# A change to a kernel

A Trainium2 kernel in Tile for eight cores. Each change is traced through the code before it is run; then its result is given, and at the end why.

## The inputs

From the reference program:

~~~python
kernel_name = 'mk_prb_d1_jaxref_r4_431418'
~~~

The reference program's inputs, by name, type and shape, before any split over the cores:

~~~text
L0_attn_hidden_states: bfloat16 [8, 512, 512]
L0_attn_w_q: bfloat16 [512, 512]
L0_attn_w_kv: bfloat16 [64, 512]
L0_attn_w_proj: bfloat16 [512, 512]
L0_attn_b_proj: bfloat16 [512]
L0_ffn_gate_w: bfloat16 [32, 512]
L0_ffn_gate_bias: bfloat16 [32]
L0_ffn_fc1_w: bfloat16 [256, 512]
L0_ffn_fc2_w: bfloat16 [512, 256]
L0_ffn_w1: bfloat16 [32, 256, 256]
L0_ffn_w2: bfloat16 [32, 256, 256]
L0_ffn_shared_up_w: bfloat16 [1024, 512]
L0_ffn_shared_down_w: bfloat16 [512, 1024]
~~~

## The kernel

This version passes the check below.

~~~python
import numpy as np
import ml_dtypes
import concourse.tile as tile
import concourse.bass as bass
from concourse import mybir
from concourse.dve_ops import TENSOR_MUL_SAT, TENSOR_TENSOR_REDUCE_ADD_MIN
from concourse.libnrt import (PhysicalAddress, get_dma_mask_from_physical,
                              logical_to_physical_core_id)
F32 = mybir.dt.float32
BF = mybir.dt.bfloat16
FP16 = mybir.dt.float16
U16 = mybir.dt.uint16
U32 = mybir.dt.uint32
I32 = mybir.dt.int32
AF = mybir.ActivationFunctionType
ALU = mybir.AluOpType
AX = mybir.AxisListType
NBF = ml_dtypes.bfloat16
def input_shard_spec():
    return {"L0_attn_hidden_states": (("core_a", "core_b", "hbm"), None, None)}
def _tables():
    d = 32
    inv = 1.0 / 10000.0 ** (np.arange(0, d, 2, dtype=np.float32) / d)
    t = np.arange(512, dtype=np.float32)
    fr = np.einsum("i,j->ij", t, inv)
    fr = np.concatenate([fr, fr], -1)
    sb = (np.arange(0, d, 2, dtype=np.float32) + 0.4 * d) / (1.4 * d)
    pw = (t - 256) / 128
    sc = sb[None, :] ** pw[:, None]
    sc = np.concatenate([sc, sc], -1)
    sgn = np.concatenate([-np.ones(16), np.ones(16)])[None, :]
    cq, sq = np.cos(fr) * sc, np.sin(fr) * sc * sgn
    ck, sk = np.cos(fr) / sc / 32, np.sin(fr) / sc / 32 * sgn
    tb = np.stack([cq, sq, ck, sk], 1)
    return np.ascontiguousarray(
        tb.reshape(4, 128, 4, 32).transpose(1, 0, 2, 3)).astype(np.float32)
def kernel(tc, ins, outs):
    nc = tc.nc
    x = ins["L0_attn_hidden_states"][0]
    W = {k[3:]: v for k, v in ins.items()}
    of = outs[0].rearrange("b s f -> (b s) f")
    E = mybir.EngineType
    p_ = np.arange(128)
    cb = np.zeros((128, 768), np.float32)
    cb[:, 0:128] = np.eye(128)
    cb[:, 128:256] = p_[:, None] < p_[None, :]
    cb[:, 640:768] = np.triu(np.full((128, 128), -1e30), 1)
    ch = np.zeros((128, 184), np.float16)
    ch[:, 0:16] = np.arange(16)
    ch[:, 16:48] = np.arange(32) - 32
    ch[:, 48:176] = (p_[:, None] % 16 == p_[None, :] % 16)
    ch[:, 176:184] = (p_[:, None] // 16 == np.arange(8)[None, :])
    tb_ = _tables().reshape(128, 512).astype(NBF)
    c16_d = nc.inline_tensor(np.concatenate([cb.astype(NBF).view(np.uint16), tb_.view(np.uint16),
                                             ch.view(np.uint16)], 1), "c16_c")
    cf = np.zeros((128, 4 + 512), np.float32)
    cf[:, 0:4] = p_[:, None] + 128 * np.arange(4)[None, :]
    cf[:, 4:] = _tables().reshape(128, 512)
    cf_d = nc.inline_tensor(cf, "cf_c")
    with tc.sbuf_pool(name="s", bufs=1) as sp, tc.psum_pool(name="pa", bufs=1) as pa:
        def T(shape, dt, name, bufs=1, tag=None):
            return sp.tile(shape, dt, name=name, bufs=bufs, tag=tag or name)
        def PS(name, shape=(128, 512), dt=F32, tag="mm", bufs=None, pool=pa):
            bufs = bufs or {"mm": 2}.get(tag, 1)
            return pool.tile(list(shape), dt, name=name, tag=tag, bufs=bufs)
        man = tc.manual_schedule(engines={E.PE, E.Activation, E.DVE, E.SP, E.Pool})
        man.__enter__()
        def tload(dst, src):
            return nc.sync.dma_start_transpose(out=dst, in_=src)
        def loadT(name, src, cols, **kw):
            t = T([128, cols // 128, src.shape[0]], BF, name, **kw)
            tload(t[:], src)
            return t
        xs = T([128, 4, 512], BF, "xs")
        for b in range(4):
            (nc.sync if b < 2 else nc.scalar).dma_start(out=xs[:, b, :], in_=x[b * 128:(b + 1) * 128, :])
        gT = loadT("gT", W["ffn_gate_w"][:, :], 512)
        xT = loadT("xT", x, 512, tag="b4")
        cct = T([128, 1464], U16, "cct")
        nc.sync.dma_start(out=cct[:], in_=c16_d[:, :])
        cbt = cct[:, 0:768].bitcast(BF)
        tabh = cct[:, 768:1280].bitcast(BF).rearrange("p (b k d) -> p b k d", b=4, k=4)
        cht = cct[:, 1280:1464].bitcast(FP16)
        idn, tri = cbt[:, 0:128], cbt[:, 128:256]
        gbias = T([128, 32], BF, "gbias")
        nc.scalar.dma_start(out=gbias[:],
                            in_=W["ffn_gate_bias"].rearrange("(o e) -> o e", o=1).broadcast_to([128, 32]))
        ones = T([128, 128], BF, "ones")
        nc.vector.memset(ones[:], 1.0)
        warm = T([128, 1], F32, "warm")
        nc.vector.memset(warm[:], 1.0)
        epst = T([128, 2], F32, "epst")
        nc.vector.memset(epst[:, 0:1], 1e-5)
        nc.vector.memset(epst[:, 1:2], 1e-30)
        nc.scalar.preload_act_table_set("natural_log_exp_and_others")
        wkvT = loadT("wkvT", W["attn_w_kv"][:, :], 512)
        cft = T([128, 516], F32, "cft")
        nc.sync.dma_start(out=cft[:], in_=cf_d[:, :])
        tab = cft[:, 4:516].rearrange("p (b k d) -> p b k d", b=4, k=4)
        wqT = loadT("wqT", W["attn_w_q"][:, :], 512)
        fc1T = loadT("fc1T", W["ffn_fc1_w"][:, :], 512)
        upT = loadT("upT", W["ffn_shared_up_w"][:, :], 512)
        w1f = W["ffn_w1"].rearrange("e i l -> (e i) l")
        w2f = W["ffn_w2"].rearrange("e l i -> (e l) i")
        w1T = [[T([128, 2, 1024], BF, f"w1T{g}{i}") for i in range(2)] for g in range(4)]
        w2T = [[T([128, 2, 1024], BF, f"w2T{g}{i}") for i in range(2)] for g in range(4)]
        downT = T([128, 8, 512], BF, "downT", 1, "upT")
        projT = T([128, 4, 512], BF, "projT")
        fc2T = T([128, 2, 512], BF, "fc2T", 1, "fc1T")
        bpr = T([128, 512], BF, "bpr")
        def wload():
            for g in range(4):
                for i in range(2):
                    r0 = g * 2048 + i * 1024
                    yield tload(w1T[g][i][:], w1f[r0:r0 + 1024, :])
                    yield tload(w2T[g][i][:], w2f[r0:r0 + 1024, :])
                if g == 1:
                    yield nc.sync.dma_start(out=bpr[0:1, :], in_=W["attn_b_proj"].rearrange("(o e) -> o e", o=1))
                    yield tload(downT[:, 0:4, :], W["ffn_shared_down_w"][:, 0:512])
                    yield tload(downT[:, 4:8, :], W["ffn_shared_down_w"][:, 512:1024])
            yield tload(projT[:], W["attn_w_proj"][:, :])
            yield tload(fc2T[:], W["ffn_fc2_w"][:, :])
        wl = wload()
        def wnext(n):
            for _ in range(n):
                next(wl, None)
        wnext(3)
        gsc = T([128, 4, 8], F32, "gsc")
        nc.gpsimd.memset(gsc[:], -1e30)
        g2 = T([128, 4, 8], F32, "g2")
        nc.gpsimd.memset(g2[:], 3e38)
        idx = T([128, 136], U16, "idx")
        nc.gpsimd.memset(idx[:, 128:136], 0)
        idw = T([128, 40], U16, "idw")
        nc.gpsimd.memset(idw[:, 32:40], 0)
        sw = T([128, 2, 4, 128], BF, "sw")
        nc.gpsimd.memset(sw[:], 0.0)
        swT = T([128, 512, 2], BF, "swT")
        cidx = T([128, 4, 40], U16, "cidx")
        nc.gpsimd.memset(cidx[:], 0)
        vaug = T([128, 4, 33], BF, "vaug")
        nc.gpsimd.memset(vaug[:, :, 32:33], 1.0)
        nc.gpsimd.memset(bpr[:], 0.0)
        yg = [T([128, 516, 2], BF, f"yg{g}") for g in range(4)]
        for g in range(4):
            nc.gpsimd.memset(yg[g][:], 0.0)
        st = T([128, 4, 6], F32, "st")
        mv = T([128, 4, 2], F32, "mv")
        rs = T([128, 4], F32, "rs")
        xn = T([128, 4, 512], BF, "xn", 1, "xnon")
        xnT = T([128, 4, 512], BF, "xnT")
        for b in range(4):
            nc.vector.bn_stats(out=st[:, b, :], in_=xs[:, b, :])
            nc.vector.bn_aggr(out=mv[:, b, :], in_=st[:, b, :])
        nc.scalar.activation(rs[:], mv[:, :, 1], AF.Ln, bias=epst[:, 0:1])
        nc.scalar.activation(rs[:], rs[:], AF.Exp, scale=-0.5)
        pb1_cm = tc.psum_pool(name="pb1", bufs=1)
        pb1 = pb1_cm.__enter__()
        GA = lambda name, shape, dt=F32: PS(name, shape, dt, tag="ga", bufs=2, pool=pb1)
        pg = GA("pg", (128, 5, 32))
        for c in range(4):
            nc.tensor.matmul(pg[:, 4, :], lhsT=ones[:], rhs=gT[:, c, :], start=(c == 0), stop=False,
                             skip_group_check=True)
        for b in range(4):
            for c in range(4):
                nc.tensor.matmul(pg[:, b, :], lhsT=xT[:, c, b * 128:(b + 1) * 128], rhs=gT[:, c, :],
                                 start=False, stop=(b == 3 and c == 3), skip_group_check=True)
        bce = lambda ap: ap.unsqueeze(2).broadcast_to([128, 4, 32])
        lg = T([128, 4, 32], F32, "lg")
        gs = T([128, 32], F32, "gs")
        tmp = T([128, 4, 32], F32, "tmpg")
        sg = T([128, 4, 32], F32, "sg")
        def normv(b):
            nc.vector.tensor_scalar(xn[:, b, :], xs[:, b, :], mv[:, b, 0:1], rs[:, b:b + 1],
                                    op0=ALU.subtract, op1=ALU.mult)
        def norm(b):
            if b < 2:
                normv(b)
            pt = PS(f"xt{b}", (128, 4, 128), BF, tag="q", bufs=2, pool=pb1)
            for c in range(4):
                nc.tensor.transpose(pt[:, c, :], xn[:, b, c * 128:(c + 1) * 128], idn)
            return pt
        xt = {}
        for b in range(2):
            xt[b] = norm(b)
        for b in (2, 3):
            normv(b)
        nc.vector.tensor_copy(gs[:], pg[:, 4, :])
        nc.vector.tensor_tensor(tmp[:], gs[:].unsqueeze(1).broadcast_to([128, 4, 32]), bce(mv[:, :, 0]), ALU.mult)
        nc.vector.tensor_tensor(lg[:], pg[:, 0:4, :], tmp[:], ALU.subtract)
        nc.vector.tensor_tensor(lg[:], lg[:], bce(rs[:]), ALU.mult)
        nc.scalar.activation(sg[:], lg[:], AF.Exp, scale=-1.0)
        for b in range(4):
            if b > 1:
                xt[b] = norm(b)
            nc.scalar.copy(xnT[:, :, b * 128:(b + 1) * 128], xt[b][:])
        nc.vector.tensor_scalar(sg[:], sg[:], 1.0, None, op0=ALU.add)
        nc.vector.reciprocal(sg[:], sg[:])
        sb = T([128, 4, 32], F32, "sb")
        nc.vector.tensor_tensor(sb[:], sg[:], gbias[:].unsqueeze(1).broadcast_to([128, 4, 32]), ALU.add)
        hs = T([128, 8, 512], BF, "hs")
        def up(i, tag):
            p = PS(f"up{i}", tag=tag, pool=pa if tag != "pp" else psp)
            for c in range(4):
                nc.tensor.matmul(p[:], lhsT=upT[:, c, i * 128:(i + 1) * 128], rhs=xnT[:, c, :],
                                 start=(c == 0), stop=(c == 3))
            nc.scalar.activation(hs[:, i, :], p[:], AF.Relu)
        def sq(i, dve):
            if dve:
                nc.vector.tensor_tensor(hs[:, i, :], hs[:, i, :], hs[:, i, :], ALU.mult)
            else:
                nc.scalar.activation(hs[:, i, :], hs[:, i, :], AF.Square)
        pk = PS("pk", (128, 4, 64), tag="mm")
        for b in range(4):
            for c in range(4):
                nc.tensor.matmul(pk[:, b, :], lhsT=xnT[:, c, b * 128:(b + 1) * 128], rhs=wkvT[:, c, :],
                                 start=(b == 0 and c == 0), stop=(b == 3 and c == 3), skip_group_check=True)
        kf = T([128, 4, 32], F32, "kf")
        nc.scalar.copy(kf[:], pk[:, :, 0:32])
        nc.scalar.copy(vaug[:, :, 0:32], pk[:, :, 32:64])
        pq, qf = {}, {}
        def qproj(b):
            pq[b] = PS(f"pq{b}", tag="q", pool=pb1, bufs=2)
            for c in range(4):
                nc.tensor.matmul(pq[b][:], lhsT=xnT[:, c, b * 128:(b + 1) * 128], rhs=wqT[:, c, :],
                                 start=(c == 0), stop=(c == 3))
            tag = "pb" if b in (0, 3) else "pT"
            qf[b] = T([128, 16, 32], BF if b < 3 else F32, f"qf{b}", {"pb": 2, "pT": 3}[tag], tag)
            nc.scalar.copy(qf[b][:].rearrange("p h d -> p (h d)"), pq[b][:])
        qproj(0)
        t8 = T([128, 16, 8], F32, "t8")
        for i in range(16):
            nc.vector.max(t8[:, i, :], sb[:, i // 4, (i % 4) * 8:(i % 4) * 8 + 8])
        t8v = t8[:].rearrange("p (b g) k -> p b g k", b=4)
        nc.vector.tensor_tensor(gsc[:, :, 0:4], t8v[:, :, :, 0], t8v[:, :, :, 1], ALU.add)
        g8 = T([128, 4, 8], F32, "g8")
        for b in range(4):
            nc.vector.max(g8[:, b, :], gsc[:, b, :])
        nc.vector.tensor_copy(g2[:, :, 0:2], g8[:, :, 0:2])
        gm = T([128, 4, 8], F32, "gm")
        for b in range(4):
            nc.vector.match_replace(gm[:, b, :], g2[:, b, :], gsc[:, b, :], -2e30)
        sel = T([128, 4, 4], BF, "sel")
        nc.vector.tensor_scalar(sel[:], gm[:, :, 0:4], -2e30, None, op0=ALU.is_equal)
        pr = GA("pr", (128, 5, 4))
        nc.tensor.matmul(pr[:, 0:4, :], lhsT=tri, rhs=sel[:], start=True, stop=False, skip_group_check=True)
        for b in range(3):
            nc.tensor.matmul(pr[:, b + 1:4, :], lhsT=ones[:],
                             rhs=sel[:, b:b + 1, :].broadcast_to([128, 3 - b, 4]),
                             start=False, stop=False, skip_group_check=True)
        for b in range(4):
            nc.tensor.matmul(pr[:, 4, :], lhsT=ones[:], rhs=sel[:, b, :], start=False, stop=(b == 3),
                             skip_group_check=True)
        qproj(3)
        xlp = T([128, 512, 2], BF, "xlp")
        def xlat(l):
            p = PS(f"xl{l}", tag=f"y{l}")
            for c in range(4):
                nc.tensor.matmul(p[:], lhsT=fc1T[:, c, l * 128:(l + 1) * 128], rhs=xnT[:, c, :],
                                 start=(c == 0), stop=(c == 3))
            nc.scalar.copy(xlp[:, :, l], p[:])
        xlat(0)
        qkT = T([128, 4, 5, 128], BF, "qkT")
        qk = [T([128, 640], BF, f"qk{b}") for b in range(4)]
        k1 = T([128, 2, 4, 32], F32, "k1", 3, "h")
        pl = nc.gpsimd
        pl.tensor_tensor(k1[:, 0], kf[:], tab[:, :, 2, :], ALU.mult)
        pl.tensor_tensor(k1[:, 1, :, 0:16], kf[:, :, 16:32], tab[:, :, 3, 0:16], ALU.mult)
        pl.tensor_tensor(k1[:, 1, :, 16:32], kf[:, :, 0:16], tab[:, :, 3, 16:32], ALU.mult)
        for b in range(4):
            pl.tensor_tensor(qk[b][:, 512:640].rearrange("p (j d) -> p j d", j=4),
                             k1[:, 0, b:b + 1, :].broadcast_to([128, 4, 32]),
                             k1[:, 1, b:b + 1, :].broadcast_to([128, 4, 32]), ALU.add)
        def rotary_ops(b, eng):
            dt, tb = (BF, tabh) if b < 3 else (F32, tab)
            q1 = T([128, 16, 32], dt, f"q1{b}", 3, "t")
            q2 = T([128, 16, 32], dt, f"q2{b}", 3, "h")
            pv = qf[b]
            bc = lambda k, lo, hi: tb[:, b, k, lo:hi].unsqueeze(1).broadcast_to([128, 16, hi - lo])
            yield eng.tensor_tensor(q1[:], pv[:], bc(0, 0, 32), ALU.mult)
            yield eng.tensor_tensor(q2[:, :, 0:16], pv[:, :, 16:32], bc(1, 0, 16), ALU.mult)
            yield eng.tensor_tensor(q2[:, :, 16:32], pv[:, :, 0:16], bc(1, 16, 32), ALU.mult)
            yield eng.tensor_tensor(qk[b][:, 0:512].rearrange("p (h d) -> p h d", d=32), q1[:], q2[:], ALU.add)
        def rotary(b, eng):
            for _ in rotary_ops(b, eng):
                pass
        def flip(b):
            tload(qkT[:, b], qk[b][:])
        rotary(3, nc.gpsimd)
        regs, shp, py, hh = {}, {}, {}, {}
        def load_counts():
            for en in (E.PE, E.Activation, E.DVE):
                _, regs[en] = nc.values_load_multi_w_load_instructions(
                    cnti[0:1, 0:4], engines=[en], min_val=1, max_val=512,
                    skip_runtime_bounds_check_because="counts of 512 tokens, at least 1")
            for g in range(4):
                n_pe, n_act, n_dve = regs[E.PE][g], regs[E.Activation][g], regs[E.DVE][g]
                sp1, sp2 = nc.tensor.shape_register(2 * g), nc.tensor.shape_register(2 * g + 1)
                nc.tensor.move_shape([sp1, sp2], [[(1, n_pe)], [(2, n_pe)]])
                sa1, sa2, sa3 = (nc.scalar.shape_register(3 * g + i) for i in range(3))
                nc.scalar.move_shape([sa1, sa2, sa3], [[(1, n_act), (512, 2)], [(1, n_act)], [(2, n_act)]])
                sv = (nc.vector.shape_register(2 * g), nc.vector.shape_register(2 * g + 1))
                nc.vector.move_shape(list(sv), [[(1, n_dve)], [(2, n_dve)]])
                shp[g] = (sp1, sp2, sa1, sa2, sa3, sv)
        msb = T([128, 4, 32], F32, "msb")
        gneg = T([128, 4, 4], F32, "gneg")
        v = T([128, 4, 4], F32, "v")
        m8 = T([128, 4, 8], F32, "m8")
        p16 = T([128, 4, 4], F32, "p16")
        c16 = T([128, 4, 4], F32, "c16")
        mk = T([128, 4, 32], F32, "mk")
        cw = T([128, 4, 32], F32, "cw")
        ws = T([128, 4], F32, "ws")
        b16 = T([128, 16, 32], FP16, "b16", 6, "swb")
        a16 = T([128, 16, 16], FP16, "a16")
        a16r = T([128, 16, 8, 16], FP16, "a16r", 3, "pT")
        nc.vector.tensor_scalar(gneg[:], gm[:, :, 0:4], -2e30, -1e30, op0=ALU.not_equal, op1=ALU.mult)
        nc.vector.tensor_tensor(msb[:].rearrange("p b (g k) -> p b g k", g=4),
                                sb[:].rearrange("p b (g k) -> p b g k", g=4),
                                gneg[:].unsqueeze(3).broadcast_to([128, 4, 4, 8]), ALU.add)
        for b in range(4):
            nc.vector.max(m8[:, b, :], msb[:, b, :])
        nc.vector.scalar_tensor_tensor(v[:], pr[:, 0:4, :], -512.0, sel[:], op0=ALU.add, op1=ALU.mult)
        for b in range(4):
            nc.vector.match_replace(mk[:, b, :], m8[:, b, :], msb[:, b, :], -2e30)
        nc.vector.tensor_scalar(p16[:], v[:], 0.0625, -0.46875, op0=ALU.mult, op1=ALU.add)
        nc.vector.scalar_tensor_tensor(cw[:], mk[:], -2e30, sg[:], op0=ALU.is_equal, op1=ALU.mult)
        nc.vector.tensor_scalar(c16[:], p16[:], 12582912.0, -12582912.0, op0=ALU.add, op1=ALU.add)
        nc.vector.tensor_reduce(ws[:], cw[:], axis=AX.X, op=ALU.add)
        nc.vector.scalar_tensor_tensor(p16[:], c16[:], -16.0, v[:], op0=ALU.mult, op1=ALU.add)
        nc.vector.reciprocal(ws[:], ws[:])
        nc.vector.tensor_tensor(a16[:], cht[:, 0:16].unsqueeze(1).broadcast_to([128, 16, 16]),
                                p16[:].rearrange("p b g -> p (b g)").unsqueeze(2).broadcast_to([128, 16, 16]),
                                ALU.is_equal)
        nc.vector.scalar_tensor_tensor(cw[:], cw[:], 2.5, bce(ws[:]), op0=ALU.mult, op1=ALU.mult)
        nc.scalar.activation(cw[:], cw[:], AF.Ln, bias=epst[:, 1:2])
        for l in range(2):
            nc.scalar.activation(sw[:, l].rearrange("p b (g z) -> p b g z", g=4)[:, :, :, 0:4],
                                 cw[:].rearrange("p b (g a l) -> p b g a l", g=4, l=2)[:, :, :, :, l], AF.Exp, scale=0.5)
        xlat(1)
        qproj(1)
        nc.vector.tensor_tensor(a16[:].rearrange("p (b g) m -> p b (g m)", b=4),
                                a16[:].rearrange("p (b g) m -> p b (g m)", b=4),
                                cft[:, 0:4].unsqueeze(2).broadcast_to([128, 4, 64]), ALU.mult)
        nc.vector.tensor_tensor(b16[:], cht[:, 16:48].unsqueeze(1).broadcast_to([128, 16, 32]),
                                c16[:].rearrange("p b g -> p (b g)").unsqueeze(2).broadcast_to([128, 16, 32]),
                                ALU.is_equal)
        for i in (0, 8):
            nc.vector.tensor_copy(a16r[:, i:i + 8],
                                  a16[:, i:i + 8, :].unsqueeze(2).broadcast_to([128, 8, 8, 16]))
        cnti = T([128, 4], I32, "cnti")
        nc.vector.tensor_scalar(cnti[:], pr[:, 4, :], 1.0, None, op0=ALU.max)
        xpos = T([128, 4, 4, 8], FP16, "xpos")
        nc.vector.tensor_tensor(xpos[:].rearrange("p g b j -> p b g j"),
                                cht[:, 176:184].unsqueeze(1).unsqueeze(1).broadcast_to([128, 4, 4, 8]),
                                v[:].unsqueeze(3).broadcast_to([128, 4, 4, 8]), ALU.mult)
        pw = [PS(f"pw{l}", (128, 4, 128), BF, tag="mm") for l in range(2)]
        for l in range(2):
            for b in range(4):
                nc.tensor.transpose(pw[l][:, b, :], sw[:, l, b, :], idn)
            (nc.vector.tensor_copy, nc.scalar.copy)[l](swT[:, :, l], pw[l][:].rearrange("p b t -> p (b t)"))
        pi = GA("pi", (128, 128))
        for b in range(4):
            for g in range(4):
                nc.tensor.matmul(pi[:, g * 32:(g + 1) * 32],
                                 lhsT=a16r[:, b * 4 + g].rearrange("p a b -> p (a b)"),
                                 rhs=b16[:, b * 4 + g, :], start=(b == 0 and g == 0), stop=(b == 3 and g == 3),
                                 skip_group_check=True)
        qproj(2)
        r0 = rotary_ops(0, nc.vector)
        next(r0)
        next(r0)
        for g in range(4):
            nc.vector.tensor_copy(idw[32 * g:32 * g + 32, 0:32], pi[32 * g:32 * g + 32, g * 32:(g + 1) * 32])
        nc.vector.tensor_copy(idx[:, 0:128], pi[:])
        for _ in r0:
            pass
        flip(0)
        wnext(1)
        load_counts()
        pc = GA("pc", (128, 128))
        nc.tensor.matmul(pc[:], lhsT=cht[:, 48:176], rhs=xpos[:].rearrange("p g b j -> p (g b j)"),
                         start=True, stop=True)
        up(0, "y0")
        up(1, "y1")
        rotary(1, nc.vector)
        flip(1)
        nc.vector.tensor_scalar(cidx[:, :, 0:32], pc[:].rearrange("p (g c) -> p g c", g=4), 512.0, None, op0=ALU.add)
        rotary(2, nc.vector)
        xg = T([128, 4, 516, 2], BF, "xg")
        swg = T([128, 516, 2], BF, "swg")
        nc.gpsimd.indirect_copy(out=swg[:].rearrange("p s l -> p (s l)").bitcast(F32),
                                data=swT[:].rearrange("p s l -> p (s l)").bitcast(F32),
                                idxs=idw[:, 0:33], i_know_this_is_slow=True)
        rw = [swg] + [T([128, 512, 2], BF, f"rw{a}") for a in range(1, 4)]
        for a in range(1, 4):
            nc.sync.dma_start(out=rw[a][0:128:32], in_=swg[a:128:32, 0:512, :])
        flip(2)
        flip(3)
        wnext(1)
        for g in range(4):
            nc.gpsimd.indirect_copy(out=xg[:, g].rearrange("p s l -> p (s l)").bitcast(F32),
                                    data=xlp[:].rearrange("p s l -> p (s l)").bitcast(F32),
                                    idxs=idx[:, g * 32:g * 32 + 33], i_know_this_is_slow=True)
        swb = []
        for g in range(4):
            for a in range(4):
                t = T([128, 512, 2], BF, f"swb{g}{a}", 6, "swb")
                nc.gpsimd.partition_broadcast(t[:].rearrange("p s l -> p (s l)"),
                                              rw[a][32 * g:32 * g + 1, 0:512, :].rearrange("p s l -> p (s l)"))
                swb.append(t)
        nc.gpsimd.tensor_tensor(warm[:], warm[:], warm[:], ALU.add)
        pb1_cm.__exit__(None, None, None)
        ps_cm = tc.psum_pool(name="pb2", bufs=1, reuse_waits="tile")
        psp = ps_cm.__enter__()
        on = T([128, 4, 512], BF, "on", 1, "xnon")
        oT = T([128, 4, 4, 128], BF, "oT", 1, "wqT")
        class Batch:
            def __init__(self, b, n):
                self.b, self.n, self.nk = b, n, 128 * (b + 1)
                self.U = {0: 4, 1: 2, 2: 1, 3: 1}[b]
                self.ps = {}
            def scores(self, half):
                b, n, U, nk = self.b, self.n, self.U, self.nk
                js = (2 * half, 2 * half + 1)
                for j in js:
                    self.ps[j] = PS(f"s{b}_{n}_{j}", tag="s", bufs=3, pool=psp)
                for u in range(U):
                    for j in js:
                        nc.tensor.matmul(self.ps[j][:, u * nk:(u + 1) * nk],
                                         lhsT=qkT[32 * j:32 * j + 32, b, n * U + u, :],
                                         rhs=qkT[32 * j:32 * j + 32, 0:b + 1, 4, :], start=True, stop=True)
            def softmax(self, j):
                U, nk = self.U, self.nk
                if j == 0:
                    self.pb = T([128, U, 4, nk], BF, f"pb{self.b}{self.n}", 2, "pb")
                ms = []
                for u in range(U):
                    s1 = self.ps[j][:, u * nk:(u + 1) * nk]
                    nmx = T([128, 1], F32, f"nmx{self.b}{self.n}{u}{j}", 8, "nmx")
                    nc.vector.custom_op(TENSOR_TENSOR_REDUCE_ADD_MIN, out=s1, in0=s1,
                                        in1=cbt[:, 768 - nk:768], s0=3e38, s1=-1.0,
                                        accum_out=nmx[:])
                    ms.append((s1, nmx))
                    if u < U - 1:
                        yield
                for u, (s1, nmx) in enumerate(ms):
                    nc.scalar.activation(self.pb[:, u, j, :], s1, AF.Exp, bias=nmx[:], scale=-1.0)
            def flip_pe(self, j, eng):
                if j == 0:
                    self.pT = T([128, 4, 4, 128], BF, f"pT{self.b}{self.n}", 3, "pT")
                p = PS(f"fl{self.b}{self.n}{j}", (128, 4, 128), BF, tag="mm")
                for kb in range(4):
                    nc.tensor.transpose(p[:, kb, :], self.pb[:, 0, j, kb * 128:(kb + 1) * 128], idn)
                eng(self.pT[:, j], p[:])
            def flip(self):
                b, n, U = self.b, self.n, self.U
                self.pT = T([128, U * 4, b + 1, 128], BF, f"pT{b}{n}", 3, "pT")
                nc.sync.dma_start_transpose(out=self.pT[:].rearrange("p h k q -> p (h k) q"),
                                            in_=self.pb[:].rearrange("p u j k -> p (u j k)"))
            def av(self):
                b, n, U, pT = self.b, self.n, self.U, self.pT
                for w in range((U + 1) // 2):
                    u0, u1 = 2 * w, min(2 * w + 2, U)
                    nh = 4 * (u1 - u0)
                    po = PS(f"po{b}{n}{w}", (128, nh, 33), tag="pp", pool=psp)
                    for h in range(nh):
                        for kb in range(b + 1):
                            nc.tensor.matmul(po[:, h, :], lhsT=pT[:, u0 * 4 + h, kb, :], rhs=vaug[:, kb, :],
                                             start=(h == 0 and kb == 0), stop=(h == nh - 1 and kb == b),
                                             skip_group_check=True)
                    rc = T([128, 8], F32, f"rc{b}{n}{w}", 2, "rc")
                    nc.vector.reciprocal(rc[:, 0:nh], po[:, :, 32])
                    h0 = (n * U + u0) * 4
                    nc.vector.tensor_tensor(
                        on[:, b, h0 * 32:(h0 + nh) * 32].rearrange("p (h d) -> p h d", d=32), po[:, :, 0:32],
                        rc[:, 0:nh].unsqueeze(2).broadcast_to([128, nh, 32]), ALU.mult)
            def out_t(self):
                b = self.b
                last = (self.n + 1) * self.U
                if b == 3:
                    cs = [self.n]
                else:
                    cs = range(4) if last == 4 else []
                if cs:
                    pt = PS(f"ot{b}{self.n}", (128, 4, 128), BF, tag="pp", pool=psp)
                    for c in cs:
                        nc.tensor.transpose(pt[:, c, :], on[:, b, c * 128:(c + 1) * 128], idn)
                    nc.scalar.copy(oT[:, b, cs[0]:cs[-1] + 1], pt[:, cs[0]:cs[-1] + 1, :])
        def ffn1(x_):
            g, e = divmod(x_, 8)
            sp1, sp2, sa1, sa2, sa3, sv = shp[g]
            o = (e % 4) * 256
            t = T([128, 2, 512], BF, f"t{x_}", 3, "t")
            h = hh[x_] = T([128, 2, 512], BF, f"h{x_}", 3, "h")
            for i in range(2):
                if i:
                    yield
                p = PS(f"u{x_}{i}")
                for l in range(2):
                    nc.tensor.matmul(p[:].shape_from_register(sp1),
                                     lhsT=w1T[g][e // 4][:, l, o + i * 128:o + i * 128 + 128],
                                     rhs=xg[:, g, 0:512, l].shape_from_register(sp2),
                                     start=(l == 0), stop=(l == 1))
                nc.vector.custom_op(TENSOR_MUL_SAT, out=t[:, i, :].shape_from_register(sv[0]),
                                    in0=p[:].shape_from_register(sv[0]),
                                    in1=swb[4 * g + e // 2][:, 0:512, e % 2].shape_from_register(sv[1]),
                                    s0=3e38, s1=0.0)
            nc.scalar.activation(h[:].shape_from_register(sa1), t[:].shape_from_register(sa1), AF.Square)
        def ffn2(x_):
            g, e = divmod(x_, 8)
            sp1, sp2, sa1, sa2, sa3, sv = shp[g]
            o = (e % 4) * 256
            if e == 0:
                py[g] = [PS(f"py{g}{l}", tag=f"y{l}") for l in range(2)]
            for l in range(2):
                for i in range(2):
                    nc.tensor.matmul(py[g][l][:].shape_from_register(sp1),
                                     lhsT=w2T[g][e // 4][:, i, o + l * 128:o + l * 128 + 128],
                                     rhs=hh[x_][:, i, :].shape_from_register(sp1),
                                     start=(e == 0 and i == 0), stop=(e == 7 and i == 1))
            if e == 7:
                for l in range(2):
                    nc.scalar.activation(yg[g][:, 0:512, l].shape_from_register(sa3),
                                         py[g][l][:].shape_from_register(sa2), AF.Copy)
        acc = [T([128, 2, 512], F32, f"acc{i}", 1, f"w1T0{i}") for i in range(2)]
        dn = {}
        def down(b, half):
            if half == 0:
                dn[b] = PS(f"dn{b}", tag="pp", pool=psp)
            p = dn[b]
            for c in range(4 * half, 4 * half + 4):
                nc.tensor.matmul(p[:], lhsT=hs[:, c, b * 128:(b + 1) * 128], rhs=downT[:, c, :],
                                 start=(c == 0), stop=False)
            if half == 0:
                nc.tensor.matmul(p[:], lhsT=ones[:], rhs=bpr[:], start=False, stop=False)
            else:
                nc.tensor.matmul(p[:], lhsT=idn, rhs=xs[:, b, :], start=False, stop=True)
                nc.scalar.copy(acc[b // 2][:, b % 2, :], p[:])
        yab = T([128, 2, 516, 2], BF, "yab", 1, "b4")
        ylT = T([128, 512, 2], BF, "ylT", 1, "xlp")
        def gather(g):
            nc.gpsimd.indirect_copy(out=yab[:, g % 2].rearrange("p s l -> p (s l)").bitcast(F32),
                                    data=yg[g][:].rearrange("p s l -> p (s l)").bitcast(F32),
                                    idxs=cidx[:, g, 0:33], i_know_this_is_slow=True)
        def join(g):
            a = yab[:, 0, 0:512, :] if g == 1 else ylT[:]
            (nc.vector if g == 3 else nc.gpsimd).tensor_tensor(ylT[:], a, yab[:, g % 2, 0:512, :], ALU.add)
        outp = {}
        def proj(b, cs=range(4), stop=False):
            if b not in outp:
                outp[b] = PS(f"out{b}", tag=f"y{b % 2}")
            for c in cs:
                nc.tensor.matmul(outp[b][:], lhsT=oT[:, b, c, :], rhs=projT[:, c, :], start=(c == 0), stop=stop)
        gath = [nc.dram_tensor(f"gath{b}", [8, 128, 512], BF) for b in range(4)]
        order = (0, 1, 2, 3)
        def fc2(b, stop=True):
            for c in range(2):
                nc.tensor.matmul(outp[b][:], lhsT=ylT[:, b * 128:(b + 1) * 128, c], rhs=fc2T[:, c, :],
                                 start=False, stop=(stop and c == 1))
        def finish(b):
            nc.vector.tensor_tensor(xs[:, b, :], outp[b][:], acc[b // 2][:, b % 2, :], ALU.add)
            nc.sync.dma_start(out=of[b * 128:(b + 1) * 128, :], in_=xs[:, b, :])
        bs = [Batch(0, 0)] + [Batch(1, n) for n in range(2)] + [Batch(2, n) for n in range(4)] + \
             [Batch(3, n) for n in range(4)]
        def pair(p):
            if p < 22:
                bs[p // 2].scores(p % 2)
        def flip_late(m):
            if m >= 36:
                bs[m // 4].flip_pe(m % 4, nc.vector.tensor_copy if m in (41, 43) else nc.scalar.copy)
        pair(0)
        for m in range(44):
            k = m - 4
            B, j = divmod(m, 4)
            sm = bs[B].softmax(j)
            f1 = ffn1(k) if 0 <= k < 32 else iter(())
            next(sm, None)
            next(f1, None)
            for _ in sm:
                pass
            for _ in f1:
                pass
            if j == 3 and B < 9:
                bs[B].flip()
            if m < 3:
                for i in (2 + 2 * m, 3 + 2 * m):
                    up(i, ("y1", "pp", "y0")[i % 3])
            if m == 0:
                pair(1)
            if m >= 36 and 2 <= k < 34:
                ffn2(k - 2)
            if m == 37:
                gather(3)
            if j % 2 == 1 and m > 1:
                pair((m + 1) // 2)
            if 5 <= B < 9 and j < 2:
                down(B - 5, j)
            if 1 < B < 10 and j == 2:
                bs[B - 2].av()
            if 1 < B < 10 and j == 3:
                bs[B - 2].out_t()
            if m < 36 and 2 <= k < 34:
                ffn2(k - 2)
            flip_late(m - 1)
            if 12 <= m < 20:
                sq(m - 12, m % 2 == 1)
            if j in (1, 3):
                wnext(1)
            if k == 20:
                gather(0)
                gather(1)
                join(1)
            if k == 27:
                gather(2)
                join(2)
            if m in (38, 39):
                proj(m - 38)
            if m == 40:
                join(3)
                fc2(0)
                bs[8].av()
            if m == 41:
                fc2(1)
                finish(0)
                bs[8].out_t()
                proj(2)
                fc2(2)
            if m == 42:
                finish(1)
                bs[9].av()
            if m == 43:
                finish(2)
                bs[9].out_t()
                proj(3, range(3))
                fc2(3, False)
        flip_late(43)
        bs[10].av()
        bs[10].out_t()
        proj(3, (3,), True)
        finish(3)
        ps_cm.__exit__(None, None, None)
        man.__exit__(None, None, None)
        with tc.collective(replica_groups=[list(range(8))], shared_outs=[g[:] for g in gath], sems=4) as cc:
            for arm in tc.SwitchCoreId([mybir.EngineType.Pool], n=512):
                rank = arm.logical % 8
                root = logical_to_physical_core_id(arm.logical - rank, arm.node_id_4 & 1, trn_type="TRN2")
                if rank:
                    pad = PhysicalAddress.from_phys(root, node_id=arm.node_id_4)
                    mask = get_dma_mask_from_physical(arm.pa.phys, root)
                    for b in order:
                        cc.remote_dma(gath[b][rank], xs[:, b, :], remote_sem=cc.sems[b],
                                      pid=pad.pnc, routing_id=pad.rid, dma_engine_mask=mask)
                else:
                    tot = 0
                    cc.wait_entry_barrier(synchronizes=[g[:] for g in gath])
                    for r in range(1, 8):
                        ph = logical_to_physical_core_id(arm.logical + r, arm.node_id_4 & 1, trn_type="TRN2")
                        tot += bin(get_dma_mask_from_physical(ph, root)).count("1")
                    for b in order:
                        cc.wait_inc(cc.sems[b], tot, acquire=[gath[b][:]])
                        nc.gpsimd.dma_start(out=outs[0][1:8, b * 128:(b + 1) * 128, :], in_=gath[b][1:8])
~~~

## The check

Each version is built for the chip and then run in the instruction-level simulator with its race detector on. The run must end, and the outputs must be finite and agree with the reference within bounds. A version can fail by a data race, a semaphore race, a deadlock, NaN or inf, wrong values, a read of memory that it has not written, or a refusal by the build. The simulator fills memory that was never written with NaN and refuses most reads of bytes that still belong to an earlier tile. Tile gives a tile its slot at its first write; tiles of one tag take their slots in the order in which the code first writes them, while other ready work may be reordered; a deadlock over slots is found when the kernel is built. The race detector takes semaphore waits and drains, with what follows from them, as order. Queue order serves between TensorE's matmuls and transposes, except in the row-tile case below; on another engine it does not order a compute instruction's write after an earlier compute instruction's read, whatever the distance. It also counts as data races, when nothing orders them, two engines on one PSUM bank and 32-partition quadrant, reads included; two matmuls from different row tiles of one tiling mode into one bank and quadrant; and two Pool instructions in which different Q7 cores both read or both write the same 16 partitions, the cores being counted from each operand's start partition. A wait on an engine's compute instruction covers its earlier compute instructions. Most reads of SBUF or PSUM bytes last written under another tensor's name are refused, padding included.

## Change 1, to the kernel above

~~~diff
--- before.py
+++ after.py
@@ -448,11 +448,11 @@
                     nc.scalar.activation(self.pb[:, u, j, :], s1, AF.Exp, bias=nmx[:], scale=-1.0)
             def flip_pe(self, j, eng):
                 if j == 0:
-                    self.pT = T([128, 4, 4, 128], BF, f"pT{self.b}{self.n}", 3, "pT")
+                    self.pT = T([128, 4, self.b + 1, 128], BF, f"pT{self.b}{self.n}", 3, "pT")
                 p = PS(f"fl{self.b}{self.n}{j}", (128, 4, 128), BF, tag="mm")
-                for kb in range(4):
+                for kb in range(self.b + 1):
                     nc.tensor.transpose(p[:, kb, :], self.pb[:, 0, j, kb * 128:(kb + 1) * 128], idn)
-                eng(self.pT[:, j], p[:])
+                eng(self.pT[:, j], p[:, 0:self.b + 1, :])
             def flip(self):
                 b, n, U = self.b, self.n, self.U
                 self.pT = T([128, U * 4, b + 1, 128], BF, f"pT{b}{n}", 3, "pT")
@@ -545,7 +545,7 @@
                                     idxs=cidx[:, g, 0:33], i_know_this_is_slow=True)
         def join(g):
             a = yab[:, 0, 0:512, :] if g == 1 else ylT[:]
-            (nc.vector if g == 3 else nc.gpsimd).tensor_tensor(ylT[:], a, yab[:, g % 2, 0:512, :], ALU.add)
+            (nc.vector if g > 1 else nc.gpsimd).tensor_tensor(ylT[:], a, yab[:, g % 2, 0:512, :], ALU.add)
         outp = {}
         def proj(b, cs=range(4), stop=False):
             if b not in outp:
@@ -567,73 +567,112 @@
             if p < 22:
                 bs[p // 2].scores(p % 2)
         def flip_late(m):
-            if m >= 36:
-                bs[m // 4].flip_pe(m % 4, nc.vector.tensor_copy if m in (41, 43) else nc.scalar.copy)
-        pair(0)
-        for m in range(44):
-            k = m - 4
-            B, j = divmod(m, 4)
-            sm = bs[B].softmax(j)
-            f1 = ffn1(k) if 0 <= k < 32 else iter(())
+            bs[m // 4].flip_pe(m % 4, nc.vector.tensor_copy if m % 2 else nc.scalar.copy)
+        def step(m, k):
+            B, j = (-1, -1) if m is None else divmod(m, 4)
+            sm = iter(()) if m is None else bs[B].softmax(j)
+            f1 = iter(()) if k is None else ffn1(k)
             next(sm, None)
             next(f1, None)
             for _ in sm:
                 pass
             for _ in f1:
                 pass
-            if j == 3 and B < 9:
+            if j == 3 and B < 6:
                 bs[B].flip()
+            if m is not None and m > 1 and j % 2 == 1:
+                pair((m + 1) // 2)
+        pair(0)
+        for m in range(4):
+            step(m, None)
             if m < 3:
                 for i in (2 + 2 * m, 3 + 2 * m):
                     up(i, ("y1", "pp", "y0")[i % 3])
             if m == 0:
                 pair(1)
-            if m >= 36 and 2 <= k < 34:
+        wnext(2)
+        nd = 0
+        for k in range(32):
+            m = None if k % 4 == 3 else 4 + 3 * (k // 4) + k % 4
+            step(m, k)
+            if m is None:
+                if k in (3, 7):
+                    for i in range(k - 3, k + 1):
+                        sq(i, i % 2 == 1)
+                elif nd < 4 and k > 11:
+                    down(nd, 0)
+                    down(nd, 1)
+                    nd += 1
+            else:
+                B, j = divmod(m, 4)
+                if B > 1 and j == 2:
+                    bs[B - 2].av()
+                if B > 1 and j == 3:
+                    bs[B - 2].out_t()
+            if k > 1:
                 ffn2(k - 2)
-            if m == 37:
-                gather(3)
-            if j % 2 == 1 and m > 1:
-                pair((m + 1) // 2)
-            if 5 <= B < 9 and j < 2:
-                down(B - 5, j)
-            if 1 < B < 10 and j == 2:
-                bs[B - 2].av()
-            if 1 < B < 10 and j == 3:
-                bs[B - 2].out_t()
-            if m < 36 and 2 <= k < 34:
-                ffn2(k - 2)
-            flip_late(m - 1)
-            if 12 <= m < 20:
-                sq(m - 12, m % 2 == 1)
-            if j in (1, 3):
+            if k % 2 == 1:
                 wnext(1)
             if k == 20:
                 gather(0)
                 gather(1)
                 join(1)
-            if k == 27:
+            if k == 28:
                 gather(2)
+        wnext(30)
+        for m in range(28, 44):
+            step(m, None)
+            if m == 28:
+                ffn2(30)
                 join(2)
-            if m in (38, 39):
-                proj(m - 38)
-            if m == 40:
+                flip_late(24)
+                flip_late(25)
+                bs[5].av()
+            elif m == 29:
+                ffn2(31)
+                gather(3)
+                flip_late(26)
+                flip_late(27)
+                bs[5].out_t()
+            elif m == 30:
+                proj(0)
+                proj(1)
+                flip_late(28)
+                bs[6].av()
+            elif m == 31:
                 join(3)
                 fc2(0)
-                bs[8].av()
-            if m == 41:
+                bs[6].out_t()
+                flip_late(29)
+            elif m == 32:
+                finish(0)
                 fc2(1)
-                finish(0)
-                bs[8].out_t()
+                flip_late(30)
+            elif m == 33:
+                finish(1)
+                flip_late(31)
+            elif m == 34:
                 proj(2)
                 fc2(2)
+                flip_late(32)
+                bs[7].av()
+            elif m == 35:
+                finish(2)
+                bs[7].out_t()
+                flip_late(33)
+            else:
+                flip_late(m - 2)
+            if m == 38:
+                bs[8].av()
+            if m == 39:
+                bs[8].out_t()
             if m == 42:
-                finish(1)
                 bs[9].av()
             if m == 43:
-                finish(2)
                 bs[9].out_t()
                 proj(3, range(3))
                 fc2(3, False)
+        flip_late(42)
         flip_late(43)
         bs[10].av()
         bs[10].out_t()
~~~

### Trace

1. The hunks, in order.
- `flip_pe`: the fourth-axis size of `pT`, the transpose loop and the copy become `self.b + 1`. Touches tags `pT` and `mm`.
- `join`: `g > 1` now runs on DVE. Touches `ylT`, `yab`.
- `flip_late`: the `m >= 36` test goes, and the engine alternates by parity.
- `step(m, k)`: softmax, ffn1, DMA flip (now `B < 6`) and `pair`. Writes tiles of tags `pb`, `nmx`, `pT`, `s`, `t`, `h`, `mm`.
- The main loop splits into m = 0..3, k = 0..31 with m = 4..27, then m = 28..43. This moves `sq`, `down`, `av`, `out_t`, `ffn2`, `wnext`, gathers, joins, `proj`, `fc2` and `finish`.
- Tail: `flip_late(42)` is added before `flip_late(43)`.

2. Coverage of m. In the k loop `m = 4 + 3 * (k // 4) + k % 4`, and None when k % 4 is 3. So k=0,1,2 gives 4,5,6; k=4 gives 7; k=16 gives 16; k=28,29,30 gives 25,26,27. With 0..3 before and 28..43 after, each softmax runs once. With m None, j = -1 skips the flip, and the `pair` line tests `m is not None`. A U=1 softmax never yields, and `next(sm, None)` runs it to its end.

3. Does every batch get a flip before `av`? Batches 0..5 flip by DMA at m=4B+3. Batches 6..10 need flip_late(24..43): 24,25 at m=28; 26,27 at 29; 28..33 at m=30..35; 34..41 at m=36..43 by `flip_late(m - 2)`; 42,43 after. `bs[5].av` is at 28 (flip at 23), `bs[6].av` at 30, `bs[7].av` at 34 (last flip, 31, at 33), `bs[8].av` at 38 (35 at 37), `bs[9].av` at 42 (39 at 41), `bs[10].av` after 43. All are covered.

4. Batch 6 is Batch(2,3): b=2, U=1, nk=384. Its `pb` is [128,1,4,384], and kb = 0..2 reads columns 0..383. The transposes write `p[:, 0:3, :]`, the copy reads the same range, and `pT` is [128,4,3,128]. `av` indexes `pT[:, u0 * 4 + h, kb, :]` with kb < 3. Unwritten `p[:, 3]` is never read. The bf16 transposes write 128-element, 4-byte-aligned runs, the form in which the Trainium skill's PSUM page says each element lands at its own address. The copy reads PSUM into SBUF on DVE or ACT, both of which may.

5. Could `pb` (two slots) lock? Batch 7 first writes at m=28 into batch 5's slot, read by the flip at 23. Batch 8 at m=32 needs batch 6's four flips, done by 29. Batch 9 at 36 needs 28..31, done by 33. Batch 10 at 40 needs 32..35, done by 37. Each release precedes its demand in program order.

6. `pT` (three slots): batch 6 first writes at m=28 into batch 3's slot, whose `av` was at m=22. Batch 7 at 30 needs batch 4's `av` (m=26, k=29). Batch 8 at 34 needs `bs[5].av` (28). Batch 9 at 38 needs `bs[6].av` (30). Batch 10 at 42 needs `bs[7].av` (34). No cycle.

7. `s` (three banks): `pair(1)` at m=0 follows softmax 0, so its second tile takes a bank whose reader is already issued. At m=3 `pair(2)` follows softmax 3; at m=5 `pair(3)` follows 4 and 5; `pair(21)` comes at m=41. Scores of different j come from different row tiles: could they share a bank unordered? Within a pair each j has its own tile, and a reused bank waits for the earlier tile's exp, which itself waited on that tile's matmuls.

8. `t` and `h` (three each): `h` of k takes the slot of k-3, whose `ffn2(k-3)` came at step k-1. At the end, `ffn2(29)` is at k=31, `ffn2(30)` at m=28 and `ffn2(31)` at m=29. The e==7 evacuation of `py[3]` thus precedes `proj(0)` and `proj(1)` at m=30 in y0 and y1. `proj(2)` at 34 needs `finish(0)` (32); `proj(3)` at 43 needs `finish(1)` (33). `py[1]`, first at `ffn2(8)`, k=10, follows `ffn2(7)` at k=9. These banks turn over in order.

9. Weights. Five loads precede the loops; `wnext(2)` makes seven, ending at w1T[1][1]. k=1 loads w2T[1][1], k=3 bpr, k=5 and 7 `downT`, k=9..15 group 2, k=17..23 group 3, k=25 `projT`, k=27 `fc2T`. First uses: ffn1(16) needs w1T[2][0] (k=9); ffn1(24) needs k=17's; ffn1(28) needs k=21's; ffn2(28), at k=30, needs k=23's. `downT` takes `upT`'s slot after `up(7)` at m=2. `wnext(30)` meets an exhausted generator with a None default. Nothing is read before its load.

10. `down` runs at k = 15, 19, 23, 27, both halves together, so `pp` is not held across an `av`. `sq(0..3)` at k=3 and `sq(4..7)` at k=7 come earlier, after all `up` calls by m=2. `acc[0]` reuses `w1T00`, last read at ffn1(3), and `acc[1]` reuses `w1T01`, last read at ffn1(7). Inside `down` only c=0 starts, and the xs matmul stops. All four `acc` rows exist before `finish(0)` at m=32.

11. Do the moved joins race Pool? gather(0), gather(1), join(1) at k=20 need yg1, written by ffn2(15) at k=17. gather(2) at k=28 needs yg2, written at k=25, and rewrites `yab[:, 0]` after join(1). join(2) at m=28 on DVE reads `ylT` and `yab[:, 0]`, both from Pool; Tile tracks both tensors and sets the waits across engines. gather(3) at m=29 follows `ffn2(31)` and writes `yab[:, 1]`, which join(2) leaves alone. join(3) at 31 precedes `fc2(0)`. The DVE operands are bf16 SBUF starting at partition 0 throughout, so the mixed-quadrant hang in the Trainium skill's VectorE page does not arise. Could DVE at join(2) wait on a Pool blocked by DVE? The last broadcast needs swb[9], released by ffn1(19), already issued on DVE. This closes.

12. Output sums: oT[0] and oT[1] come from out_t of batches 0 and 2 (m=11, 19), before proj at 30. oT[2] comes from `bs[6].out_t` at 31, before 34. oT[3] columns 0..2 come at 35, 39, 43 and column 3 in the tail. proj(3) starts only at c=0, fc2(3, False) leaves it open, and the last proj stops it. Each `finish` follows its last matmul.

13. No break was found. New sizes do not exceed the old maximum of tag `pT` (16*128), so space is unchanged. The riskiest new accesses are the batch-6 PE flip, closed by the matching `0:self.b + 1` ranges, and join(2) on DVE, closed by Tile's dependence on `ylT` and `yab`. The forecast is a pass.

Verdict before the run: it passes the check (chance of passing: 87 in 100).

### Result

The version passed the check.

## Why change 1 passed

A near version deadlocked:

~~~text
concourse.bass_interp.DeadlockException: Deadlock detected!
Tile po100_1106 (needed by I-1107, InstMatmult from kernel.py::469) is waiting for a slot of tag 'pp' of pool 'pb2' (bufs=1); all of that tag's slots are held by dn0_1059.
Tile swb31_630 (needed by I-631, InstPartitionBroadcast from kernel.py::409) is waiting for a slot of tag 'swb' of pool 's' (bufs=6); all of that tag's slots are held by swb13_618, swb20_620, swb21_622, swb22_624, swb23_626, swb30_628.
If the tiles on a line above must be live at the same time, raise bufs= for their tag or give some of them another tag.
[cut]
~~~

From that version to this one:

~~~diff
--- before.py
+++ after.py
@@ -600,6 +600,7 @@
                     for i in range(k - 3, k + 1):
                         sq(i, i % 2 == 1)
-                else:
-                    down(nd // 2, nd % 2)
+                elif nd < 4 and k > 11:
+                    down(nd, 0)
+                    down(nd, 1)
                     nd += 1
             else:
@@ -650,6 +651,4 @@
             elif m == 33:
                 finish(1)
-                down(3, 0)
-                down(3, 1)
                 flip_late(31)
             elif m == 34:
~~~

`pp` is where the near version broke. `PS` gives that tag one buffer, and `up(4)`, `up(7)`, `down`, `av` and `out_t` share it. `dn[b]` is opened when `half == 0` and released only after the copy to `acc` in `half == 1`. The passing lines `down(nd, 0)` and `down(nd, 1)` stand together under `elif nd < 4 and k > 11`, so they run at k = 15, 19, 23 and 27. In each case both halves are issued before the next `av` or `out_t`.

The near version ran `down(nd // 2, nd % 2)`, one half at each step with m None from k = 11 on. `down(0, 0)` came at k = 11 and `down(0, 1)` not before k = 15. At k = 13, m is 14, and `bs[1].av()` first writes `po100`. The message says exactly that: `po100_1106` waits for tag `pp`, held by `dn0_1059`. PE follows the written order under `tc.manual_schedule`, so the half that would free `dn0` sits behind the waiting matmul.

The `swb31` line is likely a consequence. That tile takes the slot of `swb13`, read by ffn1(14) and ffn1(15), which lie behind the stuck PE.

The deciding rule comes from the code (`bufs=1`, program order) and the message: a one-slot tile must be released before a later tile of its tag is written. The build found the cycle, so nothing reached a chip.

The trace in hindsight. The forecast was right. Step 10 decided it: `down` "runs at k = 15, 19, 23, 27, both halves together, so `pp` is not held across an `av`". That is the fact the near version broke. One false step: step 1 says "the fourth-axis size of `pT`", but the edit changes the third of four sizes, the second 4 in `[128, 4, 4, 128]`. Recounting the flips, weight loads, `swb` release, `pb` and `pT` slots and `proj` banks gives the trace's numbers. The pass agrees with its closing of the batch-6 PE flip and the DVE join in the simulator; a chip was not run. No step rested on left-out lines.

To carry over. When work in a manually scheduled kernel is moved to other loop steps, list every tile of a one-slot PSUM tag with its first write and its last read, and check that no other tile of that tag is first written in between. A helper split into halves keeps its slot until the second half's copy.
